# A change to a kernel

A Trainium2 kernel in raw Bass. Each change is traced through the code before it is run; then its result is given, and at the end why.

## The inputs

From the reference program:

~~~python
kernel_name = 'mk_conv_preact_d2_conv_nchw512_d53f94'
~~~

The reference program's inputs, by name, type and shape:

~~~text
x: float32 [2, 512, 64, 64]
L0_conv_ln_w: float32 [512]
L0_conv_ln_b: float32 [512]
L0_conv_in_proj_w: float32 [2048, 512]
L0_conv_conv_w: float32 [1024, 4]
L0_conv_conv_b: float32 [1024]
L0_conv_x_proj_w: float32 [64, 1024]
L0_conv_dt_proj_w: float32 [1024, 32]
L0_conv_dt_proj_b: float32 [1024]
L0_conv_A_log: float32 [1024, 16]
L0_conv_D_skip: float32 [1024]
L0_conv_out_proj_w: float32 [512, 1024]
L1_conv_w_qkv: float32 [1536, 512]
L1_conv_w_out: float32 [512, 512]
L1_conv_b_out: float32 [512]
~~~

## The kernel

This version passes the check below. Parts that the changes do not touch are left out, as marked.

~~~python
import concourse.bass as bass
from concourse import mybir
from concourse.alu_op_type import AluOpType
from contextlib import ExitStack
FP32 = mybir.dt.float32
FP32R = mybir.dt.float32r
ALU = mybir.AluOpType
ACT = mybir.ActivationFunctionType
AX = mybir.AxisListType
P = 128
BATCH, DIM, TOKENS = 2, 512, 4096
CT = DIM // P
T = 512
CB = TOKENS // T
CHUNKS = BATCH * CB
INNER, STATE, TAPS, RANK = 1024, 16, 4, 32
JT = INNER // P
STEPS = JT * STATE
GROUP = DIM // 32
LN_EPS = 1e-5
GN_EPS = 1e-5
H_RING, HC_RING, X_RING = 4, 4, 3
SUM_LAG = 3
BLOCKS = T // P
BY_VECTOR = (2, 5, 8, 11, 14, 15)
BY_TENSOR = (0, 1, 3, 4, 6, 7, 9, 10, 12, 13)
N_V, N_T = len(BY_VECTOR), len(BY_TENSOR)
Y_AFTER, DU_AFTER = 5, 13
Y_BANK, DU_BANK = (Y_AFTER + 1) % X_RING, (DU_AFTER + 2) % X_RING
def ring_bank(n):
    return (n + (n > Y_AFTER) + (n > DU_AFTER)) % X_RING
def scans_before(n):
    return 2 if Y_AFTER < n <= Y_AFTER + 2 or n > DU_AFTER else 3
NORM, MEAN, CENTER = (3, 4, 6, 7), (6, 8, 11, 12), 15
SQUARE, VARIANCE = (17, 20), (18, 19, 21, 22)
RSTD, NEWTON, SCALE, AFFINE = 24, 26, 27, 28
OUT_MM = ((0, 0, 1, 3, 5, 6, 9, 10), (13, 16, 16, 18, 19, 21, 23, 24), (28, 29, 29, 32, 32, 35, 35, 38),
          (42, 44, 45, 48, 48, 51, 51, 54))
OUT_ADD = (12, 27, 41, 57)
IN_MM = ((39, 41, 42, 44), (53, 54, 55, 57), (59, 60, 61, 62), (65, 66, 67, 68), (70, 71, 73, 74), (76, 77, 78, 80),
         (82, 83, 84, 86), (88, 89, 90, 92))
TAP3, CONV, TANH, SILU = 2, 4, 5, 7
X_MM, DBL, DT_SPLIT, B_TURN = (94, 95, 96, 96, 97, 98, 99, 100), 102, 104, 105
DT_MM, SP_ABS, SP_EXP, SP_ROUND, SP_LN, SP_REST, SP_SUM, SP_DELTA = 14, 0, 1, 3, 6, 4, 8, 9
DU, DU_TURN, DU_T, DU_COPY = 10, DU_AFTER - 1, DU_AFTER, 15
Z_MM, Z_TANH, Z_SILU = (2, 3, 6, 9), 10, 12
Y_COPY, Y_BACK, Y_SKIP, Y_GATE = 3, Y_AFTER - 1, Y_AFTER + 1, 7
def wait(engine, sem, value):
    if isinstance(value, int) and value <= 0:
        return
    engine.wait_ge(sem, value)
def group_coefficients(nc, ctx, block, name, stats, tiles, per_tile, averages, psum, scale, bias):
    mv = ctx.enter_context(nc.sbuf_tensor(f"{name}_mean_var", [P, tiles, 2], FP32))
    gm = ctx.enter_context(nc.sbuf_tensor(f"{name}_group_mean", [P, tiles], FP32))
    dev = ctx.enter_context(nc.sbuf_tensor(f"{name}_spread", [P, tiles], FP32))
    gv = ctx.enter_context(nc.sbuf_tensor(f"{name}_group_var", [P, tiles], FP32))
    tmp = ctx.enter_context(nc.sbuf_tensor(f"{name}_tmp", [P, tiles], FP32))
    v_step = ctx.enter_context(nc.semaphore(f"{name}_v_step"))
    mean_mm = ctx.enter_context(nc.semaphore(f"{name}_mean_mm"))
    var_mm = ctx.enter_context(nc.semaphore(f"{name}_var_mm"))
    a_step = ctx.enter_context(nc.semaphore(f"{name}_a_step"))
    mean_ps, var_ps = psum[:, 0:tiles], psum[:, 64:64 + tiles]
    def vector(dve, done):
        count = [0]
        def step(instruction):
            count[0] += 1
            instruction.then_inc(v_step, 1)
            dve.wait_ge(v_step, count[0])
# ... lines 69 to 87 left out
    def tensor(pe):
        pe.wait_ge(v_step, tiles)
        pe.matmul(mean_ps, averages, mv[:, :, 0], start=True, stop=True).then_inc(mean_mm, 1)
        pe.wait_ge(v_step, tiles + 4)
        pe.matmul(var_ps, averages, dev[:, :], start=True, stop=True).then_inc(var_mm, 1)
    def scalar(act):
        act.wait_ge(v_step, tiles + 5)
        act.activation(scale, gv[:, :], ACT.Ln).then_inc(a_step, 1)
        act.wait_ge(a_step, 1)
        act.activation(scale, scale, ACT.Exp, scale=-0.5).then_inc(a_step, 1)
    return vector, tensor, scalar
def mamba_and_linear_attention(nc, x, ln_w, ln_b, in_proj, conv_w, conv_b, x_proj, dt_proj, dt_b, a_log, d_skip,
                               out_proj, qkv, q_rows, w_out1, b_out1, out):
    x_v = x.rearrange("b (ct p) (cb t) -> b cb p ct t", p=P, t=T)
    x2_d = nc.dram_tensor("x2", [BATCH, DIM, TOKENS], FP32).ap()
    x2_v = x2_d.rearrange("b (ct p) (cb t) -> b cb ct p t", p=P, t=T)
    x_tile_v = x.rearrange("b (ct p) (cb t) -> b cb ct p t", p=P, t=T)
    bc_d = nc.dram_tensor("b_and_c_rows", [2 * STATE, T], FP32).ap()
    outer = ExitStack()
    with outer:
        def sb(name, shape, stack=outer, dtype=FP32):
            return stack.enter_context(nc.sbuf_tensor(name, shape, dtype))
        def sem(name):
            return outer.enter_context(nc.semaphore(name))
        identity = sb("identity", [P, P])
        averages = sb("averages", [P, P])
        x2_stats = sb("x2_stats", [P, CT, CHUNKS, 6])
        layer0 = ExitStack()
        with layer0:
# ... lines 117 to 127 left out
            channel_mean = sb("channel_mean", [P, P], layer0)
            eps = sb("eps", [P, 1], layer0)
            keep_now = sb("keep_now", [P, 2], layer0)
            units = sb("units", [P, 2], layer0)
            one, minus_one = units[:, 0:1], units[:, 1:2]
            keep = sb("keep", [P, CHUNKS + 2], layer0)
            gn_scale = sb("gn_scale", [P, BATCH * CT], layer0)
            gn_bias = sb("gn_bias", [P, BATCH * CT], layer0)
            c_rows = sb("c_rows", [P, STATE, T], layer0)
            b_rows = sb("b_rows", [P, N_V, T], layer0)
            b_diag = sb("b_diag", [P, N_T, BLOCKS, P], layer0)
            xs = sb("xs", [P, 2, JT, T], layer0)
            xn = sb("xn", [P, 2, CT, T], layer0)
            sq = sb("sq", [P, T], layer0)
            raw = sb("raw", [P, T + TAPS - 1], layer0)
            zs = sb("zs", [P, T], layer0)
            halo = sb("halo", [P, JT, TAPS - 1], layer0)
            carry = sb("carry", [P, STEPS], layer0)
            sp_e = sb("sp_e", [P, T], layer0)
            sp_w = sb("sp_w", [P, T], layer0)
            sp_l = sb("sp_l", [P, T], layer0)
            delta = sb("delta", [P, 2, T], layer0)
            du = sb("du", [P, T], layer0)
            du_t = sb("du_t", [P, 2, T], layer0)
            da = sb("da", [P, X_RING, T], layer0)
            hs = sb("hs", [P, H_RING, T], layer0)
# ... lines 154 to 156 left out
            banks = [layer0.enter_context(nc.psum_tensor(f"bank{i}", [P, T], FP32)) for i in range(8)]
            y_ps, x_ps = banks[0], banks[1:4]
            du_ps, pa, pb, pout = banks[4:8]
            in_ps = (pa, pa, pout, pa, pout, pa, pout, pa)
            bc_rows = sq[3 * RANK:, :]
            squares = (sq[:, :], raw[:, 0:T])
            w_in_loaded, w_out_loaded = sem("w_in_loaded"), sem("w_out_loaded")
            weights_in = sem("weights_in")
            xin_stage = [sem(f"x_stage{i}") for i in range(2)]
            stats_done = sem("stats_done")
            consts = sem("consts")
            halved = sem("halved")
            dt_high = sem("dt_high")
            a_exp = sem("a_exp")
            gn_done = sem("gn_done")
            n_weights = 9
            with ExitStack() as setup:
                stage = c_rows[:, :, :].rearrange("p (a n) t -> p a (n t)", a=2)
                w_dt_raw = xs[0:3 * RANK, 0, 0:INNER // T, :].rearrange("p a t -> p (a t)")
                first_stats = sq[:, 0:BATCH * CT * CB * 6]
# ... lines 177 to 182 left out
                def _(sp):
                    x_rows = x.rearrange("b (ct p) l -> (b ct) p l", p=P)
                    sp.dma_start(w_in[:, :, :], in_proj.rearrange("(ct p) n -> p ct n", p=P)).then_inc(w_in_loaded, 16)
                    sp.dma_start(w_x[:, :, :], x_proj.rearrange("(j p) n -> p j n", p=P)).then_inc(weights_in, 16)
                    sp.dma_start(w_dt_raw, dt_proj).then_inc(weights_in, 16)
                    sp.dma_start(w_conv[:, :, :], conv_w).then_inc(weights_in, 16)
                    sp.dma_start(b_conv[:, :], conv_b).then_inc(weights_in, 16)
                    sp.dma_start(b_dt[:, :], dt_b).then_inc(weights_in, 16)
                    sp.dma_start(skip[:, :], d_skip).then_inc(weights_in, 16)
                    sp.dma_start(w_ln[:, :], ln_w).then_inc(weights_in, 16)
                    sp.dma_start(b_ln[:, :], ln_b).then_inc(weights_in, 16)
                    sp.dma_start(neg_a[:, :, :], a_log).then_inc(weights_in, 16)
                    for i in range(BATCH * CT):
                        wait(sp, stats_done, CB * (i - 1))
                        sp.dma_start(stage[:, i % 2, 0:TOKENS], x_rows[i]).then_inc(xin_stage[i % 2], 16)
                    sp.dma_start(w_out[:, :, :], out_proj.rearrange("(j p) n -> p j n", p=P)).then_inc(w_out_loaded, 16)
                @block.gpsimd
                def _(pool):
                    pool.memset(identity[:, :], 1.0).then_inc(consts, 1)
                    pool.memset(averages[:, :], 1.0 / GROUP).then_inc(consts, 1)
                    pool.memset(channel_mean[:, :], 1.0 / DIM).then_inc(consts, 1)
                    pool.memset(keep[:, :], 1.0).then_inc(consts, 1)
                    pool.memset(halo[:, :, :], 0.0).then_inc(consts, 1)
                    pool.memset(carry[:, :], 0.0).then_inc(consts, 1)
                    pool.memset(eps[:, :], LN_EPS).then_inc(consts, 1)
                    pool.memset(one[:, :], 1.0).then_inc(consts, 1)
                    pool.memset(minus_one[:, :], -1.0).then_inc(consts, 1)
                    pool.wait_ge(consts, 9)
                    pool.affine_select(out=identity[:, :], in_=identity[:, :], compare_op=ALU.is_equal, fill=0.0,
                                       base=0, pattern=[[-1, P]], channel_multiplier=1).then_inc(consts, 1)
                    groups = averages[:, :].rearrange("p (a g) -> p a g", g=GROUP)
                    pool.affine_select(out=groups, in_=groups, compare_op=ALU.is_ge, fill=0.0, base=0,
                                       pattern=[[-GROUP, P // GROUP], [0, GROUP]],
                                       channel_multiplier=1).then_inc(consts, 1)
                    pool.memset(keep[:, CB:CB + 1], 0.0).then_inc(consts, 1)
                    pool.wait_ge(consts, 12)
                    pool.affine_select(out=groups, in_=groups, compare_op=ALU.is_ge, fill=0.0, base=GROUP - 1,
                                       pattern=[[GROUP, P // GROUP], [0, GROUP]],
                                       channel_multiplier=-1).then_inc(consts, 1)
                    pool.wait_ge(w_in_loaded, 16)
                    pool.tensor_scalar(w_in[:, :, INNER:], w_in[:, :, INNER:], 0.5, None, ALU.mult).then_inc(halved, 1)
                    pool.wait_ge(weights_in, 16 * n_weights)
                    pool.tensor_scalar(w_conv[:, :, :], w_conv[:, :, :], 0.5, None, ALU.mult).then_inc(halved, 1)
                    pool.tensor_scalar(b_conv[:, :], b_conv[:, :], 0.5, None, ALU.mult).then_inc(halved, 1)
                    pool.tensor_copy(w_dt[:, :], w_dt_raw).then_inc(dt_high, 1)
                    pool.wait_ge(dt_high, 1)
                    low = slice(2 * RANK, 3 * RANK)
                    pool.tensor_tensor(w_dt[low, :], w_dt_raw[low, :], w_dt[low, :], ALU.subtract).then_inc(halved, 1)
                    pool.wait_ge(halved, 4)
                    pool.wait_ge(a_exp, 1)
                    pool.tensor_scalar(neg_a[:, :, :], neg_a[:, :, :], -1.0, None, ALU.mult).then_inc(halved, 1)
                @block.vector
                def _(dve):
                    for i in range(BATCH * CT):
                        dve.wait_ge(xin_stage[i % 2], 16 * (i // 2 + 1))
                        for k in range(CB):
                            dve.bn_stats(first_stats[:, i, 6 * k:6 * k + 6],
                                         stage[:, i % 2, k * T:(k + 1) * T]).then_inc(stats_done, 1)
                    dve.wait_ge(stats_done, BATCH * CT * CB)
                    gc_vector(dve, gn_done)
                @block.tensor
                def _(pe):
                    pe.wait_ge(consts, 13)
                    gc_tensor(pe)
                @block.scalar
                def _(act):
                    act.wait_ge(weights_in, 16 * n_weights)
                    act.activation(neg_a[:, :, :], neg_a[:, :, :], ACT.Exp).then_inc(a_exp, 1)
                    gc_scalar(act)
# ... lines 252 to 267 left out
            conv_step = sem("conv_step")
            halo_saved = sem("halo_saved")
            tanh_x = sem("tanh_x")
            xs_ready = sem("xs_ready")
            x_mm = sem("x_mm")
            dt_split = sem("dt_split")
            dbl_ready = sem("dbl_ready")
            bc_stored = sem("bc_stored")
            c_loaded = [sem(f"c_loaded{n}") for n in range(STATE)]
            b_loaded = [sem(f"b_loaded{v}") for v in range(N_V)]
            dt_mm = sem("dt_mm")
            dt_read = sem("dt_read")
            sp_exp = sem("sp_exp")
            sp_step = sem("sp_step")
            sp_rest = sem("sp_rest")
            sp_ln = sem("sp_ln")
            sp_sum = sem("sp_sum")
            delta_ready = sem("delta_ready")
            z_mm = sem("z_mm")
# ... lines 287 to 294 left out
            dbu_ready = sem("dbu_ready")
            h_ready = sem("h_ready")
            hc_ready = sem("hc_ready")
# ... lines 298 to 304 left out
            x2_stored = [sem(f"x2_stored{i}") for i in range(2)]
            def settle(engine, fence):
                engine.sem_inc(fence, 1)
            def chunk_loop(body):
                def on(engine):
                    body(engine, -1, False, True, False)
                    body(engine, 0, True, True, False)
                    with engine.Fori(1, CHUNKS - 1) as c:
                        body(engine, c, True, True, True)
                    body(engine, CHUNKS - 1, True, False, True)
                    body(engine, CHUNKS, False, False, True)
                return on
            with ExitStack() as main:
                block = main.enter_context(nc.Block())
                def sync_chunk(sp, c, scan, front, project):
# ... lines 320 to 333 left out
                                             xres[:, k % 2, :]).then_inc(x2_stored[k % 2], 16)
                    if front:
                        wait(sp, hc_ready, STEPS * c + STATE)
                        settle(sp, sp_fence)
                        sp.wait_ge(dbl_ready, f + 1)
                        sp.dma_start(bc_d, bc_rows).then_inc(bc_stored, 16)
                        sp.wait_ge(bc_stored, 16 * (f + 1))
                        settle(sp, sp_fence)
                        for n in range(STATE):
                            if n in BY_VECTOR:
                                v = BY_VECTOR.index(n)
                                wait(sp, dbu_ready, N_V * (JT * (c + 1) - 1) + v + 1)
                                sp.dma_start(b_rows[:, v, :],
                                             bc_d[n:n + 1, :].partition_broadcast(P)).then_inc(b_loaded[v], 16)
                            wait(sp, hc_ready, STEPS * c + (JT - 1) * STATE + n + 1)
                            sp.dma_start(c_rows[:, n, :],
                                         bc_d[STATE + n:STATE + n + 1, :].partition_broadcast(P)
                                         ).then_inc(c_loaded[n], 16)
                def scalar_chunk(act, c, scan, front, project):
                    f = c + 1
                    for j in range(JT):
                        for n in range(STATE):
                            tile, slot = JT * c + j, STATE * j + n
                            step = STEPS * c + slot
                            if scan and n % 2 == 0 and slot > 0:
                                col = slot - 2
                                act.wait_ge(h_ready, step)
                                act.activation(carry[:, col:col + 2], hs[:, col % H_RING:col % H_RING + 2, T - 1],
                                               ACT.Copy, scale=keep_now[:, 0:1]).then_inc(carried, 1)
                            if scan and slot == 0 and not (isinstance(c, int) and c == 0):
                                act.wait_ge(h_ready, step)
                                act.activation(carry[:, STEPS - 2:STEPS], hs[:, H_RING - 2:H_RING, T - 1], ACT.Copy,
                                               scale=keep_now[:, 0:1]).then_inc(carried, 1)
                            if (scan or front) and j == 0 and n == 0:
                                wait(act, carried, STEPS // 2 * c)
                                wait(act, halo_saved, JT * f)
                                act.activation(keep_now[:, :], keep[:, bass.ds(c + 1, 2)], ACT.Copy).then_inc(keep_set, 1)
                                act.wait_ge(keep_set, c + 2)
                            target = slot + 2
                            if scan if target < STEPS else front:
                                jn, nn = target // STATE % JT, target % STATE
                                if nn == 0:
                                    act.wait_ge(delta_ready, tile + 2)
                                wait(act, h_ready, step + (3 - scans_before(nn) if nn in BY_VECTOR else 0) if scan else 0)
                                if nn == Y_AFTER + 3 and nn in BY_VECTOR:
                                    wait(act, y_skip, tile)
                                act.activation(x_ps[ring_bank(nn)][:, :] if nn in BY_VECTOR else da[:, nn % X_RING, :],
                                               delta[:, jn % 2, :], ACT.Exp,
                                               scale=neg_a[:, jn, nn:nn + 1]).then_inc(da_ready, 1)
                            if front and slot == 0:
                                wait(act, z_mm, JT * c)
                                settle(act, act_fence)
                                act.dma_start(xn[:, f % 2, :, :], x_v[f // CB, f % CB]).then_inc(x_loaded, 16)
                            if front and slot in NORM:
                                ct = NORM.index(slot)
                                if ct == 0:
# ... lines 390 to 487 left out
                def vector_chunk(dve, c, scan, front, project):
                    f = c + 1
                    for j in range(JT):
                        for n in range(STATE):
# ... lines 492 to 509 left out
                            if front and slot == SCALE:
                                dve.wait_ge(newton, 4 * f + 4)
                                dve.tensor_tensor(xn[:, f % 2, :, :], xn[:, f % 2, :, :],
                                                  pa[:, :].unsqueeze(1).broadcast_to([P, CT, T]),
                                                  ALU.mult).then_inc(scaled, 1)
                            for t in range(JT) if front else ():
                                if slot == IN_MM[t][-1] + CONV:
                                    dve.wait_ge(tap3, JT * f + t + 1)
                                    k = (TAPS - 1) * (JT * f + t)
                                    for s in range(1, TAPS):
                                        wait(dve, conv_step, k + s - 1)
                                        w = w_conv[:, t, TAPS - 1 - s:TAPS - s]
                                        dve.scalar_tensor_tensor(in_ps[t][:, :], raw[:, TAPS - 1 - s:TAPS - 1 - s + T], w,
                                                                 in_ps[t][:, :], ALU.mult,
                                                                 ALU.add).then_inc(conv_step, 1)
                                if slot == IN_MM[t][-1] + SILU:
                                    dve.wait_ge(tanh_x, JT * f + t + 1)
                                    half = xs[:, f % 2, t, :]
                                    dve.scalar_tensor_tensor(half, half, 1.0, in_ps[t][:, :], ALU.add,
                                                             ALU.mult).then_inc(xs_ready, 1)
                            if front and slot == DT_SPLIT:
                                dve.wait_ge(dbl_ready, f + 1)
# ... lines 532 to 534 left out
                            if scan and n == Z_SILU:
                                dve.wait_ge(tanh_z, tile + 1)
                                dve.scalar_tensor_tensor(zs[:, :], zs[:, :], 1.0, pb[:, :], ALU.add,
                                                         ALU.mult).then_inc(zs_ready, 1)
                            if n == Y_SKIP and ((scan and j > 0) or (project and j == 0)):
                                jp, o = (j - 1) % JT, (c if j > 0 else c - 1)
                                dve.wait_ge(y_back, tile)
                                dve.scalar_tensor_tensor(xs[:, o % 2, jp, :], xs[:, o % 2, jp, :], skip[:, jp:jp + 1],
                                                         x_ps[Y_BANK][:, :], ALU.mult, ALU.add).then_inc(y_skip, 1)
                            if project and slot in OUT_ADD:
                                ct = OUT_ADD.index(slot)
# ... lines 546 to 551 left out
                                dve.tensor_tensor(xres[:, ct % 2, :], pout[:, :], xres[:, ct % 2, :],
                                                  ALU.add).then_inc(x2_ready, 1)
                                dve.wait_ge(x2_ready, CT * o + ct + 1)
                                dve.bn_stats(x2_stats[:, ct, bass.ds(o, 1), :].rearrange("p a s -> p (a s)"),
                                             xres[:, ct % 2, :]).then_inc(x2_stat, 1)
                            if front and j == JT - 1 and n in BY_TENSOR:
                                w = BY_TENSOR.index(n)
                                dve.wait_ge(b_turned, f + 1)
                                wait(dve, dbu_mm, N_T * (tile if scan else 0) + (w + 1 if scan else 0))
                                row = pa[:, 0:BLOCKS * 2 * STATE].rearrange("p (q r) -> p q r", q=BLOCKS)
                                dve.tensor_tensor(b_diag[:, w, :, :],
                                                  identity[:, :].unsqueeze(1).broadcast_to([P, BLOCKS, P]),
                                                  row[:, :, n:n + 1].broadcast_to([P, BLOCKS, P]),
                                                  ALU.mult).then_inc(diag_ready, 1)
                            def pairs_done(back):
                                return STEPS // 2 * c + (slot + back) // 2 + 1
                            if scan and n + 1 in BY_VECTOR:
                                nn = n + 1
                                v = BY_VECTOR.index(nn)
                                if v == 0:
                                    dve.wait_ge(du_copied, tile + 1)
                                if j == 0:
                                    dve.wait_ge(b_loaded[v], 16 * (c + 1))
                                wait(dve, hc_ready, step + 2 - H_RING)
                                wait(dve, carried, pairs_done(1 - H_RING))
                                dve.tensor_tensor(hs[:, nn % H_RING, :], du_ps[:, :], b_rows[:, v, :],
                                                  ALU.mult).then_inc(dbu_ready, 1)
                            if scan:
                                dve.wait_ge(da_ready, step + 1)
                                if n in BY_VECTOR:
                                    dve.wait_ge(dbu_ready, N_V * tile + BY_VECTOR.index(n) + 1)
                                    decay, inflow = x_ps[ring_bank(n)][:, :], hs[:, n % H_RING, :]
                                else:
                                    dve.wait_ge(dbu_mm, N_T * tile + BY_TENSOR.index(n) + 1)
                                    wait(dve, hc_ready, step + 1 - H_RING)
                                    wait(dve, carried, pairs_done(-H_RING))
                                    decay, inflow = da[:, n % X_RING, :], x_ps[ring_bank(n)][:, :]
                                dve.tensor_tensor_scan(hs[:, n % H_RING, :], decay, inflow,
                                                       carry[:, STATE * j + n:STATE * j + n + 1], ALU.mult,
                                                       ALU.add).then_inc(h_ready, 1)
                def gpsimd_chunk(pool, c, scan, front, project):
                    for j in range(JT):
                        for n in range(STATE):
# ... lines 595 to 600 left out
                            if (front if j == 7 else scan) and n == SP_SUM:
                                pool.wait_ge(sp_ln, nt + 1)
                                pool.wait_ge(dt_read, nt + 1)
                                pool.tensor_tensor(delta[:, (j + 1) % 2, :], delta[:, (j + 1) % 2, :], sp_l[:, :],
                                                   ALU.add).then_inc(sp_sum, 1)
                            if (front if j == 7 else scan) and n == SP_DELTA:
                                pool.wait_ge(sp_sum, nt + 1)
# ... lines 608 to 610 left out
                            if (front if j == 7 else scan) and n == DU:
                                cn, jn = (c + 1 if j == 7 else c), (j + 1) % JT
                                pool.wait_ge(delta_ready, nt + 1)
                                wait(pool, xs_ready, JT * cn + jn + 1)
                                wait(pool, du_turned, nt)
                                wait(pool, du_copied, nt)
                                settle(pool, pool_fence)
                                pool.tensor_tensor(du[:, :], delta[:, jn % 2, :], xs[:, cn % 2, jn, :],
                                                   ALU.mult).then_inc(du_ready, 1)
                            if n == Y_GATE and ((scan and j > 0) or (project and j == 0)):
                                jp, o = (j - 1) % JT, (c if j > 0 else c - 1)
                                pool.wait_ge(y_skip, tile)
                                pool.wait_ge(zs_ready, tile)
                                settle(pool, pool_fence)
                                pool.tensor_tensor(xs[:, o % 2, jp, :], xs[:, o % 2, jp, :], zs[:, :],
                                                   ALU.mult).then_inc(gated, 1)
                            if scan:
                                if j == 0:
                                    pool.wait_ge(c_loaded[n], 16 * (c + 1))
                                pool.wait_ge(h_ready, step + 1)
                                wait(pool, n_summed, step + 1 - HC_RING)
                                pool.tensor_tensor(hc[:, n % HC_RING, :], hs[:, n % H_RING, :], c_rows[:, n, :],
                                                   ALU.mult).then_inc(hc_ready, 1)
                def tensor_chunk(pe, c, scan, front, project):
                    f = c + 1
                    for j in range(JT):
                        for n in range(STATE):
                            tile, slot = JT * c + j, STATE * j + n
                            step = STEPS * c + slot
                            if n == Y_BACK and ((scan and j > 0) or (project and j == 0)):
                                pe.wait_ge(y_copied, tile)
                                if scan:
                                    pe.wait_ge(h_ready, step)
                                for q in range(BLOCKS):
                                    mm = pe.transpose(x_ps[Y_BANK][:, q * P:(q + 1) * P],
                                                      sp_l[:, q * P:(q + 1) * P], identity[:, :])
                                mm.then_inc(y_back, 1)
                            if n == DU_TURN and (front if j == 7 else scan):
                                pe.wait_ge(du_ready, tile + 2)
                                wait(pe, h_ready, step if scan else 0)
                                for q in range(BLOCKS):
                                    mm = pe.transpose(x_ps[DU_BANK][:, q * P:(q + 1) * P], du[:, q * P:(q + 1) * P],
                                                      identity[:, :])
                                mm.then_inc(du_turned, 1)
                            target = slot + 2
                            nn, jn = target % STATE, target // STATE % JT
                            if (scan if target < STEPS else front) and nn in BY_TENSOR:
                                w = BY_TENSOR.index(nn)
                                cn = c if target < STEPS else c + 1
                                if w == 0:
                                    pe.wait_ge(du_t_ready, JT * cn + jn + 1)
                                if jn == 0:
                                    pe.wait_ge(diag_ready, N_T * cn + w + 1)
                                wait(pe, h_ready, step + 3 - scans_before(nn) if scan else 0)
                                if nn == Y_AFTER + 3:
                                    wait(pe, y_skip, tile)
                                for q in range(BLOCKS):
                                    mm = pe.matmul(x_ps[ring_bank(nn)][:, q * P:(q + 1) * P],
                                                   du_t[:, jn % 2, q * P:(q + 1) * P], b_diag[:, w, q, :], start=True, stop=True)
                                mm.then_inc(dbu_mm, 1)
                            if front and slot == B_TURN:
                                pe.wait_ge(dt_split, f + 1)
                                pe.wait_ge(xs_ready, JT * (f + 1))
                                settle(pe, pe_fence)
                                for q in range(BLOCKS):
                                    mm = pe.transpose(pa[:, q * 2 * STATE:(q + 1) * 2 * STATE],
                                                      bc_rows[:, q * P:(q + 1) * P],
                                                      identity[3 * RANK:, 3 * RANK:])
                                mm.then_inc(b_turned, 1)
                            if front and slot in MEAN:
                                ct = MEAN.index(slot)
                                pe.wait_ge(gn_applied, CT * f + ct + 1)
                                if ct == 0:
                                    wait(pe, diag_ready, N_T * f)
                                mm = pe.matmul(pa[:, :], channel_mean[:, :], xn[:, f % 2, ct, :], start=ct == 0,
                                               stop=ct == CT - 1)
                                if ct == CT - 1:
                                    mm.then_inc(mean_mm, 1)
                            if front and slot in VARIANCE:
                                ct = VARIANCE.index(slot)
# ... lines 691 to 693 left out
                            for t in range(JT) if front else ():
                                for ct in range(CT):
# ... lines 696 to 707 left out
                                    if ct == CT - 1:
                                        mm.then_inc(in_mm, 1)
                            for k in range(JT) if front else ():
                                if slot != X_MM[k]:
# ... lines 712 to 715 left out
                                if k == JT - 1:
                                    mm.then_inc(x_mm, 1)
                            if n == DT_MM and (scan if j < 6 else front):
                                if scan:
# ... lines 720 to 773 left out
                def _(sp):
                    for i in range(2):
                        sp.sem_inc(x2_stored[i], 16)
                    chunk_loop(sync_chunk)(sp)
                    for i in range(2):
                        sp.wait_ge(x2_stored[i], 16 * (CHUNKS * CT // 2 + 1))
                @block.scalar
                def _(act):
                    chunk_loop(scalar_chunk)(act)
                @block.vector
                def _(dve):
                    chunk_loop(vector_chunk)(dve)
                @block.gpsimd
                def _(pool):
                    chunk_loop(gpsimd_chunk)(pool)
                @block.tensor
                def _(pe):
                    pe.wait_ge(w_out_loaded, 16)
                    chunk_loop(tensor_chunk)(pe)
        layer1 = ExitStack()
        with layer1:
# ... lines 795 to 815 left out
            banks = [layer1.enter_context(nc.psum_tensor(f"l1_bank{i}", [P, T], FP32)) for i in range(8)]
# ... lines 817 to 835 left out
            PAIRS = CB // 2
            KEYS, VALUES, OUTPUT = range(3)
            out_v = out.rearrange("b (ct p) (cb t) -> b cb p ct t", p=P, t=T)
            def pass_loop(pair, b, number):
                def on(engine):
                    pair(engine, b, number, 0)
                    with engine.Fori(1, PAIRS - 1) as i:
                        pair(engine, b, number, i)
                    pair(engine, b, number, PAIRS - 1)
                return on
            def y_out(u):
                return keys[:, :, u * T:(u + 1) * T]
            def products(pe, out, left, right):
                pairs = ((0, 0), (0, 1), (1, 0))
                for ct in range(CT):
                    for number, (l, r) in enumerate(pairs):
                        last = ct == CT - 1 and number == len(pairs) - 1
                        mm = pe.matmul(out, left(l, ct), right(r, ct), start=ct == 0 and number == 0, stop=last)
                return mm
# ... lines 855 to 861 left out
                def _(sp):
                    def load(b, cb, u):
                        sp.dma_start(xl[:, u, :, :], x2_d[b].rearrange("(ct p) (cb t) -> cb p ct t", p=P, t=T)[cb]
                                     ).then_inc(loaded[u], 16)
                    load(0, 0, 0)
                    sp.dma_start(ek[:, 0, :, :], qkv[:, DIM:2 * DIM].rearrange("(ct p) n -> p ct n", p=P)
                                 ).then_inc(w1_loaded, 16)
                    def load_rest():
                        sp.dma_start(ek[:, 1, :, :], qkv[:, 2 * DIM:].rearrange("(ct p) n -> p ct n", p=P)
                                     ).then_inc(w1_rest_loaded, 16)
                        sp.dma_start(w_q[:, :, :], q_rows.rearrange("(m p) n -> p m n", p=P)
                                     ).then_inc(w1_rest_loaded, 16)
                        sp.dma_start(w_o[:, :, :], w_out1.rearrange("(m p) n -> p m n", p=P)
                                     ).then_inc(w1_rest_loaded, 16)
                        sp.dma_start(b_o[:, :], b_out1).then_inc(w1_rest_loaded, 16)
                    def pair(sp, b, number, i):
                        for u in range(2):
                            a, q = CB * b + 2 * i + u, 3 * CB * b + CB * number + 2 * i + u
                            same = not (isinstance(i, int) and i == PAIRS - 1 and u == 1)
                            nb, ncb = (b, 2 * i + u + 1) if same else (b + (number == OUTPUT), 0)
                            if nb < BATCH:
                                wait(sp, normed, CT * q)
                                if number == OUTPUT and not (isinstance(i, int) and i == 0 and u == 0):
                                    settle(sp, sp1_fence)
                                    sp.wait_ge(y_ready, CT * a)
                                settle(sp, sp1_fence)
                                load(nb, ncb, 1 - u)
                            if number == OUTPUT:
                                sp.wait_ge(y_ready, CT * (a + 1))
                                settle(sp, sp1_fence)
                                sp.dma_start(out_v[b, 2 * i + u], y_out(u)).then_inc(stored[u], 16)
                        if b == 0 and number == KEYS and isinstance(i, int) and i == 0:
                            load_rest()
                    for b in range(BATCH):
                        for number in (KEYS, VALUES, OUTPUT):
                            pass_loop(pair, b, number)(sp)
                    for u in range(2):
                        sp.wait_ge(stored[u], 16 * BATCH * PAIRS)
                @block.gpsimd
                def _(pool):
                    pool.memset(context[:, :, :], 0.0).then_inc(zeroed, 1)
                    def pair(pool, b, number, i):
                        for u in range(2):
                            q = 3 * CB * b + CB * number + 2 * i + u
                            for ct in range(CT):
                                pool.wait_ge(normed, CT * q + ct + 1)
                                pool.tensor_tensor(xg_parts[1][:, u, ct, :], xg[:, ct % 2, :],
                                                   xg_parts[0][:, u, ct, :], ALU.subtract).then_inc(lowered, 1)
                        if b == 0 and number == KEYS and isinstance(i, int) and i == 0:
                            pool.wait_ge(w1_rest_loaded, 64)
                            pool.tensor_copy(w_v[0][:, :, :], ek[:, 1, :, :]).then_inc(v_split, 1)
                            pool.wait_ge(v_split, 1)
                            pool.tensor_tensor(w_v[1][:, :, :], ek[:, 1, :, :], w_v[0][:, :, :],
                                               ALU.subtract).then_inc(v_split, 1)
                    for b in range(BATCH):
                        for number in (KEYS, VALUES, OUTPUT):
                            pass_loop(pair, b, number)(pool)
# ... lines 919 to 921 left out
                    def normalize(b, u, q, tiles):
                        wait(act, xg_used, q - 1)
                        for ct in tiles:
                            k = CT * b + ct
                            wait(act, lowered, CT * q + ct - 1)
                            for target in (xg[:, ct % 2, :], xg_parts[0][:, u, ct, :]):
                                normal = act.activation(target, xl[:, u, ct, :], ACT.Identity,
                                                        scale=gn1_scale[:, k:k + 1], bias=gn1_bias[:, k:k + 1])
                            normal.then_inc(normed, 1)
                    def exponentials(u, cb, a, m):
                        if m == 0:
                            wait(act, tr_mm, CT * (a - 1))
                            settle(act, act_fence)
                        act.activation(ek[:, u, m, :], keys[:, m, bass.ds(cb * T, T)], ACT.Exp,
                                       bias=neg_max[:, m:m + 1],
                                       accum_out=key_sum[:, m, bass.ds(cb, 1)]).then_inc(exp_done, 1)
# ... lines 938 to 986 left out
                def _(dve):
                    gc_vector(dve, gn1_done)
                    dve.wait_ge(k_high, 1)
                    dve.tensor_tensor(w_k[1][:, :, :], ek[:, 0, :, :], w_k[0][:, :, :], ALU.subtract).then_inc(k_split, 1)
                    dve.wait_ge(zeroed, 1)
                    def pair(dve, b, number, i):
                        for u in range(2):
                            a = CB * b + 2 * i + u
                            cb = 2 * i + u
                            if number == KEYS:
                                for m in range(CT):
                                    dve.wait_ge(k_copied, CT * a + m + 1)
                                    settle(dve, dve_fence)
                                    dve.tensor_reduce(key_max[:, m, bass.ds(cb, 1)],
                                                      keys[:, m, bass.ds(cb * T, T)], AX.X,
                                                      ALU.max).then_inc(k_maxed, 1)
                            if number == VALUES:
                                for lb in range(CT):
                                    block_no = CT * a + lb
                                    dve.wait_ge(tr_mm, block_no + 1)
                                    wait(dve, ctx_mm, block_no - 1)
                                    dve.tensor_copy(ek_t[:, lb % 2, :], banks[2 + lb % 2][:, :]).then_inc(ek_copied, 1)
                            if number == OUTPUT:
                                wait(dve, stored[u], 16 * (PAIRS * b + i))
                                for o in range(CT):
                                    dve.wait_ge(y_mm, CT * a + o + 1)
                                    dve.scalar_tensor_tensor(y_out(u)[:, o, :], banks[o][:, :], b_o[:, o:o + 1],
                                                             xl[:, u, o, :], ALU.add, ALU.add).then_inc(y_ready, 1)
                    for b in range(BATCH):
                        pass_loop(pair, b, KEYS)(dve)
                        dve.wait_ge(k_maxed, CT * CB * (b + 1))
                        dve.tensor_reduce(neg_max[:, :], key_max[:, :, :], AX.X, ALU.max).then_inc(max_step, 1)
                        dve.wait_ge(max_step, b + 1)
                        dve.tensor_scalar(neg_max[:, :], neg_max[:, :], -1.0, None, ALU.mult).then_inc(max_ready, 1)
                        pass_loop(pair, b, VALUES)(dve)
                        dve.wait_ge(exp_done, CT * CB * (b + 1))
                        dve.tensor_reduce(inv_sum[:, :], key_sum[:, :, :], AX.X, ALU.add).then_inc(sum_step, 1)
                        dve.wait_ge(sum_step, 2 * b + 1)
                        dve.reciprocal(inv_sum[:, :], inv_sum[:, :]).then_inc(sum_step, 1)
                        dve.wait_ge(ctx_mm, CT * CB * (b + 1))
                        for m in range(CT):
                            for lo in (0, 64):
                                dve.tensor_copy(context[lo:lo + 64, m, lo:lo + 64],
                                                banks[4 + m][lo:lo + 64, lo:lo + 64]).then_inc(ctx_copied, 1)
                        dve.wait_ge(sum_step, 2 * b + 2)
                        wait(dve, m_mm, CT * b)
                        for m in range(CT):
                            dve.wait_ge(g_mm, CT * b + m + 1)
                            dve.tensor_scalar(g_sb[:, m, :], banks[m][:, :], inv_sum[:, m:m + 1], None,
                                              ALU.mult).then_inc(g_ready, 1)
                        for ct in range(CT):
                            dve.wait_ge(m_high, CT * b + ct + 1)
                            dve.tensor_tensor(m_sb[1][:, ct, :], banks[ct][:, :], m_sb[0][:, ct, :],
                                              ALU.subtract).then_inc(m_ready, 1)
                        dve.wait_ge(w1_rest_loaded, 64)
                        pass_loop(pair, b, OUTPUT)(dve)
# ... lines 1043 to 1047 left out
                    def context_products(block_no, lb, start, stop):
                        pe.wait_ge(v_copied, block_no + 1)
                        pe.wait_ge(ek_copied, block_no + 1)
                        for m in range(CT):
                            mm = pe.matmul(banks[4 + m][:, 0:P], v_t[:, lb % 2, m * P:(m + 1) * P],
                                           ek_t[:, lb % 2, m * P:(m + 1) * P], start=start, stop=stop)
                        mm.then_inc(ctx_mm, 1)
# ... lines 1055 to 1114 left out
def kernel(**inputs):
# ... lines 1116 to 1119 left out
    def rows(v, k):
        v = _np.asarray(v)
        return _np.ascontiguousarray(_np.moveaxis(v.reshape((k, 128) + v.shape[1:]), 0, 1))
# ... lines 1123 to 1143 left out
    for name, a in laid.items():
        a = _np.ascontiguousarray(a)
        arrays[f"in_{name}"] = a
        args.append(nc.dram_tensor(f"in_{name}", a.shape, _mybir.dt.from_np(a.dtype), kind="ExternalInput").ap())
    args.append(nc.dram_tensor("out_0", (2, 512, 4096), _mybir.dt.float32, kind="ExternalOutput").ap())
# ... lines 1149 to 1152 left out
~~~

## The check

Each version is built for the chip and then run in the instruction-level simulator with its race detector on. The run must end, and the outputs must be finite and agree with the reference within bounds. A version can fail by a data race, a semaphore race, a deadlock, NaN or inf, wrong values, a read of memory that it has not written, or a refusal by the build. The simulator fills memory that was never written with NaN and refuses most reads of bytes that still belong to an earlier tile. The race detector takes semaphore waits and drains, with what follows from them, as order. Queue order serves between TensorE's matmuls and transposes, except in the row-tile case below; on another engine it does not order a compute instruction's write after an earlier compute instruction's read, whatever the distance. It also counts as data races, when nothing orders them, two engines on one PSUM bank and 32-partition quadrant, reads included; two matmuls from different row tiles of one tiling mode into one bank and quadrant; and two Pool instructions in which different Q7 cores both read or both write the same 16 partitions, the cores being counted from each operand's start partition. A wait on an engine's compute instruction covers its earlier compute instructions. Most reads of SBUF or PSUM bytes last written under another tensor's name are refused, padding included.

## Change 1, to the kernel above

~~~diff
--- before.py
+++ after.py
@@ -22,6 +22,7 @@
 H_RING, HC_RING, X_RING = 4, 4, 3
 SUM_LAG = 3
 BLOCKS = T // P
+STRIP = 32
 BY_VECTOR = (2, 5, 8, 11, 14, 15)
 BY_TENSOR = (0, 1, 3, 4, 6, 7, 9, 10, 12, 13)
 N_V, N_T = len(BY_VECTOR), len(BY_TENSOR)
@@ -135,7 +136,8 @@
             gn_bias = sb("gn_bias", [P, BATCH * CT], layer0)
             c_rows = sb("c_rows", [P, STATE, T], layer0)
             b_rows = sb("b_rows", [P, N_V, T], layer0)
-            b_diag = sb("b_diag", [P, N_T, BLOCKS, P], layer0)
+            b_diag = sb("b_diag", [P, N_T, BLOCKS, STRIP], layer0)
+            strip_identity = sb("strip_identity", [P, STRIP], layer0)
             xs = sb("xs", [P, 2, JT, T], layer0)
             xn = sb("xn", [P, 2, CT, T], layer0)
             sq = sb("sq", [P, T], layer0)
@@ -164,7 +166,7 @@
             weights_in = sem("weights_in")
             xin_stage = [sem(f"x_stage{i}") for i in range(2)]
             stats_done = sem("stats_done")
-            consts = sem("consts")
+            consts, strips_made = sem("consts"), sem("strips_made")
             halved = sem("halved")
             dt_high = sem("dt_high")
             a_exp = sem("a_exp")
@@ -233,6 +235,9 @@
                     pool.tensor_scalar(neg_a[:, :, :], neg_a[:, :, :], -1.0, None, ALU.mult).then_inc(halved, 1)
                 @block.vector
                 def _(dve):
+                    dve.wait_ge(consts, 13)
+                    dve.tensor_reduce(strip_identity[:, :], identity[:, :].rearrange("p (g c) -> p c g", c=STRIP), AX.X,
+                                      ALU.add).then_inc(strips_made, 1)
                     for i in range(BATCH * CT):
                         dve.wait_ge(xin_stage[i % 2], 16 * (i // 2 + 1))
                         for k in range(CB):
@@ -560,8 +565,8 @@
                                 wait(dve, dbu_mm, N_T * (tile if scan else 0) + (w + 1 if scan else 0))
                                 row = pa[:, 0:BLOCKS * 2 * STATE].rearrange("p (q r) -> p q r", q=BLOCKS)
                                 dve.tensor_tensor(b_diag[:, w, :, :],
-                                                  identity[:, :].unsqueeze(1).broadcast_to([P, BLOCKS, P]),
-                                                  row[:, :, n:n + 1].broadcast_to([P, BLOCKS, P]),
+                                                  strip_identity[:, :].unsqueeze(1).broadcast_to([P, BLOCKS, STRIP]),
+                                                  row[:, :, n:n + 1].broadcast_to([P, BLOCKS, STRIP]),
                                                   ALU.mult).then_inc(diag_ready, 1)
                             def pairs_done(back):
                                 return STEPS // 2 * c + (slot + back) // 2 + 1
@@ -664,9 +669,12 @@
                                 wait(pe, h_ready, step + 3 - scans_before(nn) if scan else 0)
                                 if nn == Y_AFTER + 3:
                                     wait(pe, y_skip, tile)
+                                settle(pe, pe_fence)
                                 for q in range(BLOCKS):
-                                    mm = pe.matmul(x_ps[ring_bank(nn)][:, q * P:(q + 1) * P],
-                                                   du_t[:, jn % 2, q * P:(q + 1) * P], b_diag[:, w, q, :], start=True, stop=True)
+                                    for lo in range(0, P, STRIP):
+                                        mm = pe.matmul(x_ps[ring_bank(nn)][:, q * P + lo:q * P + lo + STRIP],
+                                                       du_t[lo:lo + STRIP, jn % 2, q * P:(q + 1) * P],
+                                                       b_diag[lo:lo + STRIP, w, q, :], start=True, stop=True)
                                 mm.then_inc(dbu_mm, 1)
                             if front and slot == B_TURN:
                                 pe.wait_ge(dt_split, f + 1)
~~~

### Trace

1. The hunks, in order.
 - A constant `STRIP = 32` is added.
 - `b_diag` goes from `[P, 10, 4, 128]` to `[P, 10, 4, 32]`, and a new `strip_identity` `[128, 32]` is allocated.
 - A semaphore `strips_made` is added.
 - In the setup block, the Vector program gains `dve.wait_ge(consts, 13)` and a `tensor_reduce` from `identity` into `strip_identity`.
 - In `vector_chunk`, the diagonal build reads `strip_identity`, and both broadcast shapes end in 32.
 - In `tensor_chunk`, `settle(pe, pe_fence)` is added. Each of the four 128-row matmuls per step becomes four 32-row matmuls into `x_ps[ring_bank(nn)]`, and `dbu_mm` is incremented on the last one.

2. Space. `b_diag` was 10·4·128·4 = 20480 bytes per partition and is now 10·4·32·4 = 5120. `strip_identity` adds 128. SBUF use falls.

3. Does the new Vector wait end, and does it cover `identity`? Pool increments `consts` by nine memsets (9), two `affine_select`s (11), the `keep` memset (12) and the last `affine_select` (13). The identity select is one of these, so `wait_ge(consts, 13)` needs all of them. Pool reaches 13 before it waits on `w_in_loaded`, and none of its earlier waits needs Vector. The wait therefore ends and orders the read after the write of `identity`.

4. Is the reduce right and legal? `identity` is viewed as `p c g` with g = 4 and c = 32, and the sum runs over g, the innermost axis, which is in the free dimension. `strip_identity[p, c]` is the sum of `identity[p, 32g + c]`, which is 1 when p mod 32 = c and 0 otherwise. The output has 32 elements per partition, fp32 in SBUF. This is a legal Vector operation.

5. Nobody waits on `strips_made`. Is `strip_identity` ordered before its first read? Its only reader is on Vector, in `vector_chunk`. After the reduce, Vector issues 2·4·8 = 64 `bn_stats`, then `dve.wait_ge(stats_done, BATCH * CT * CB)`, that is 64. A wait on an engine's compute instruction covers the earlier compute instructions on it, so the reduce has completed before any diagonal build. The bytes are written in full under their own name. This place is closed.

6. The diagonal build. `row[:, :, n:n + 1]` is `[P, 4, 1]` in `pa`, broadcast to `[P, 4, 32]`. The other input is in SBUF, so only one tensor input is in PSUM. The result is `b_diag[p, w, q, c]` = (p mod 32 = c) · B at token q·128 + p. The waits on `b_turned` and `dbu_mm` are unchanged, and `diag_ready` still increments once per build.

7. Do the values of the new product agree? For q = 1, lo = 32, the output columns are 160 to 191. Column 160 + c is the sum over k in 32..63 of `du_t[k, jn % 2, 128 + m]` · `b_diag[k, w, 1, c]`. Only k = 32 + c survives. The old product at column 128 + 32 + c picked the same k. The four strips cover columns 0–127 of the block, and q = 3, lo = 96 ends at column 511. The same holds for the first and last trips, so the arithmetic is right.

8. Operand legality. Stationary is 32 partitions × 128 columns; moving is 32 partitions × 32 columns. Both start at partition lo = 0, 32, 64 or 96, which are legal row tile positions. The output is 128 partitions × 32 fp32 inside a 2 KiB bank. Each matmul has `start=True`, which clears the written bits of the whole bank but not the data. Nothing accumulates afterwards, so earlier strips keep their values.

9. Counts. `dbu_mm` still goes up once per step, by the matmul q = 3, lo = 96. `settle` only does `engine.sem_inc(fence, 1)`, and none of the printed lines waits on `pe_fence`. No deadlock follows from them.

10. Are the sixteen matmuls of a step ordered with each other? Take chunk body c = −1 with `front`: target ≥ 128 happens at j = 7, slot 126, where target = 128, nn = 0, w = 0. `ring_bank(0)` = 0, so the bank is `x_ps[0]`. The first matmul reads partitions 0–31 (row tile 0) and writes columns 0–31 on all four quadrants. The second reads partitions 32–63 (row tile 32) and writes columns 32–63 of the same bank on the same four quadrants. Tiles 64 and 96 follow, then q = 1 returns to tile 0.

11. Could anything between them close this? The inner loop has no wait, no drain and no `then_inc` except on the final `mm`. `settle(pe, pe_fence)` stands before `for q`, so whatever it does, it does not separate lo = 0 from lo = 32. The Trainium skill's PSUM page says that different row tiles may not access one bank at the same time, and that software must synchronize them. It adds that two such writes of one tiling mode into one bank × quadrant raise the collision error. The tensor engine page has matmuls of different row groups starting about 4 ns apart, so they do overlap. Program order of completion does not stop the concurrent accesses.

12. Does the old code escape this? It used K = 128, one row tile over the full array, so queue order served. The `B_TURN` transposes use K = 32, but always at partitions 96–127, so they stay in one row tile. The new loop is the first printed place where several row tiles of the 32-row mode meet in one bank. The check counts exactly this pair as a data race.

13. Other engines on the bank. Vector reads it only after `dbu_mm` reaches its count, and the wait on `h_ready` and, for nn = 0, the one on `du_t_ready` before the matmuls protect earlier readers. With row tiles, the increment on the last matmul comes after all others in completion order, so this side adds no earlier fault.

14. Parts of `tensor_chunk` and `vector_chunk` are left out; the finding does not need them, since the whole inner loop is printed.

15. Weighing. Values, shapes, space, the new Vector reduce and the counts all hold. One fault remains: matmuls from row tiles 0, 32, 64 and 96 write one PSUM bank and the same quadrants with nothing ordering them. It occurs on every schedule, first at slot 126 of chunk −1. The forecast is a data race reported on `x_ps[0]` between the first two strip matmuls.

Verdict before the run: it fails with a data race (chance of passing: 4 in 100).

### Result

The version failed with a data race.

~~~text
PsumBankConflict: PSUM bank conflict (core 0): PE WRITE(bank1) and the earlier PE WRITE(bank1) both use PSUM bank 1, partitions 0-31, and nothing orders them: the earlier instruction is PE instruction #60 and engine PE is only synchronized with PE instructions through #59. PSUM collision: two Tensor Engine matmuls from different row tiles (stationary operands at SBUF partitions 0 and 32, tiling mode 32x128) write the same PSUM bank quadrant (partitions 0-127 and 0-127) without ordering. The PE array runs different row tiles of one tiling mode concurrently; on trn2 this is NRT error 1004 (PSUM_COLLISION) at 4 or more fp32 columns per matmul and silently wrong sums at 1-2 columns.
Prior Instruction I-9032 :  PE Matmult out=[dt.float32@bank1_set:[[512, 128], [1, 32]]] in=[dt.float32@b_diag_set:[[1280, 32], [1, 32]], dt.float32@du_t_set:[[1024, 32], [1, 128]]] start_tensor_calc=True stop_tensor_calc=True tile_size=(32, 128) tile_position=(0, 0) 
Current Instruction I-9033 :  PE Matmult out=[dt.float32@bank1_set+32:[[512, 128], [1, 32]]] in=[dt.float32@b_diag_set+40960:[[1280, 32], [1, 32]], dt.float32@du_t_set+32768:[[1024, 32], [1, 128]]] start_tensor_calc=True stop_tensor_calc=True tile_size=(32, 128) tile_position=(32, 0) 
~~~

## Trying a fix

Step 10 already found this. The message's current write I-9033, tile position (32, 0), is strip lo = 32. I-9032, at (0, 0) and PE #60, is lo = 0. Both write bank1, which is `x_ps[0]`, and nothing orders them: PE is synchronized only through #59.

~~~diff
--- before.py
+++ after.py
@@ -299,4 +299,5 @@
             da_ready = sem("da_ready")
             dbu_ready = sem("dbu_ready")
+            strip_mm = sem("strip_mm")
             h_ready = sem("h_ready")
             hc_ready = sem("hc_ready")
@@ -671,9 +672,13 @@
                                     wait(pe, y_skip, tile)
                                 settle(pe, pe_fence)
-                                for q in range(BLOCKS):
-                                    for lo in range(0, P, STRIP):
+                                for lo in range(0, P, STRIP):
+                                    if lo > 0:
+                                        pe.wait_ge(strip_mm, 3 * (N_T * (JT * cn + jn) + w) + lo // STRIP)
+                                    for q in range(BLOCKS):
                                         mm = pe.matmul(x_ps[ring_bank(nn)][:, q * P + lo:q * P + lo + STRIP],
                                                        du_t[lo:lo + STRIP, jn % 2, q * P:(q + 1) * P],
                                                        b_diag[lo:lo + STRIP, w, q, :], start=True, stop=True)
+                                    if lo + STRIP < P:
+                                        mm.then_inc(strip_mm, 1)
                                 mm.then_inc(dbu_mm, 1)
                             if front and slot == B_TURN:
~~~

With `lo` outermost, each row tile's four matmuls stay in queue order, and three waits on `strip_mm` separate the tiles. The count starts at 3 · 0 + 1 for target 128 of chunk −1, rises by three per product and ends at 3840. `dbu_mm` still rises once per step; reuse of a bank by a product goes through `h_ready`, and for nn = 0 through `du_t_ready`. New risks are one more semaphore, more wait instructions in the loop body, and a fault in left-out lines that the first one hid. Chance of passing: 85 in 100.

The patched version passed the check.

The run confirms that ordering the row tiles ends the race and that strip values and counts hold; the patched version was not run on a chip. It cures the fault and keeps the narrow `b_diag`. It gives up the overlap of the four row tiles within a product, through three waits per product. The added `settle(pe, pe_fence)` stayed in, and no run tested the patched version without it.

## Why change 1 failed

The rule that decides the case is in the message and on the Trainium skill's PSUM page: queue order does not serve between different row tiles of one tiling mode that write one bank and quadrant; here the disjoint columns of the two writes in the message did not help. Before the change each matmul of this loop contracted all 128 partitions in one full-array tile, where TensorE order is enough.

A chip would be harmed too. Both sources give error 1004 at 4 or more fp32 columns per matmul, and each strip writes 32 (not run on a chip).

The trace in hindsight. The forecast was right, and by the real cause. Steps 10 and 11 decided it, and they hold.

Step 13 is false where it says "Vector reads it only after `dbu_mm` reaches its count". For n = 8 and n = 11 `ring_bank(n)` is also 0. There ScalarE writes `x_ps[0]`, and Vector reads it after `da_ready` and `dbu_ready`. The finding does not depend on this.

Step 9 leaves other uses of `pe_fence` to left-out lines. The failing run did not test the strip values of step 7 or the later cross-engine order. The patched version passed with the same strips and the same `dbu_mm` count, which bears out both within the check.

To carry over. When a matmul is cut along the contraction into row tiles of one tiling mode, check whether pieces in different row tiles write the same PSUM bank and quadrant with no wait between them. Disjoint output columns and TensorE queue order do not make that safe.
